# A change to a kernel

A Trainium2 kernel in raw Bass. Each change is traced through the code before it is run; then its result is given, and at the end why.

## The inputs

From the reference program:

~~~python
kernel_name = 'mk_prb_d1_jaxref_r4_10bb3b'
~~~

The reference program's inputs, by name, type and shape:

~~~text
L0_attn_x: float32 [1, 4096, 256]
L0_attn_W_in: float32 [256, 768]
L0_attn_b_in: float32 [768]
L0_attn_k0: float32 [1, 256, 128]
L0_attn_k1: float32 [1, 256, 128]
L0_attn_gamma: float32 [256]
L0_attn_beta: float32 [256]
L0_attn_W_out: float32 [256, 256]
L0_attn_b_out: float32 [256]
L0_ffn_w_gate: int32 [768, 256]
L0_ffn_w_up: int32 [768, 256]
L0_ffn_w_down: int32 [256, 768]
~~~

## The kernel

This version passes the check below. Parts that the changes do not touch are left out, as marked.

~~~python
from contextlib import ExitStack
import concourse.bass as bass
from concourse import mybir
P = 128
ALU = mybir.AluOpType
ACT = mybir.ActivationFunctionType
F32 = mybir.dt.float32
F16 = mybir.dt.float16
BF16 = mybir.dt.bfloat16
I32 = mybir.dt.int32
U32 = mybir.dt.uint32
AX = mybir.AxisListType
def hyena_ffn_kernel(nc, x, W_in, b_in, k0, k1, gamma, beta, W_out, b_out, w_gate, w_up, w_down, out):
    T, D = x.shape[1], x.shape[2]
    K = k0.shape[2]
    H = w_gate.shape[0]
    NB = T // P
    KD = D // P
    HB = H // P
    CG = 16
    CH = CG // 2
    NG = D // CG
    CR = 32
    NR = D // CR
    CUTS = (0, 4, 12, 20, 28, NB)
    NBATCH = len(CUTS) - 1
    PB = 8
    NPB = NB // PB
    CHUNK = 512
    TPC = CHUNK // P
    NCHUNK = T // CHUNK
    STEPS = NCHUNK * HB
    SG = STEPS // NG
    PAIRS = 3 * HB // 2
    W = 2 * K
    PER_V = D * 2 * W
    EPS = 1e-5
    TINY = 1e-30
    EXPONENT = 0x7F800000
    XN_MAX = 16.0
    TOP = 2.0 ** 15
    KTOP = 2.0 ** 8
    EXACT = 2048.0
# ... lines 44 to 47 left out
    taps_seq = nc.dram_tensor("taps_seq", [2 * PER_V + K], F16, kind="Internal").ap()
    with ExitStack() as ctx:
        def sb(name, shape, dt=F32):
            return ctx.enter_context(nc.sbuf_tensor(name, shape, dt))
        def sem(name):
            return ctx.enter_context(nc.semaphore(name))
        def bank(name):
            return ctx.enter_context(nc.psum_tensor(name, [P, 512], F32))
# ... lines 56 to 64 left out
        wo = sb("wo", [P, 2, KD, D], F16)
# ... lines 66 to 71 left out
        ident32 = sb("ident32", [P, P])
        stats = sb("stats", [P, 8, 6])
# ... lines 74 to 86 left out
        ymax = sb("ymax", [P, NG, NB])
# ... lines 88 to 93 left out
        def borrow(name, flat, n):
            at[name] = at.get(name, 0) + n
            assert at[name] <= flat.shape[1]
            return flat[:, at[name] - n:at[name]]
# ... lines 98 to 117 left out
        ysc = vx_flat[0][:, 0:4 * D].rearrange("p (r d) -> p r d", d=D)
# ... lines 119 to 125 left out
        y_bank = [*bank_p, bank_g, bank_u]
# ... lines 127 to 132 left out
        dve_chain, pool_chain = sem("dve_chain"), sem("pool_chain")
# ... lines 134 to 145 left out
        unit_ready, unit_tp, unit_h, unit_l = sem("unit_ready"), sem("unit_tp"), sem("unit_h"), sem("unit_l")
# ... lines 147 to 151 left out
        lo_copied, c_added, y1_ready, y1h_ready, y1l_ready, y2_ready = (
            sem("lo_copied"), sem("c_added"), sem("y1_ready"), sem("y1h_ready"), sem("y1l_ready"), sem("y2_ready"))
        gate_mm, up_mm, sg_ready, h_ready, hh_ready, hl_ready, down_mm, folded = (
            sem("gate_mm"), sem("up_mm"), sem("sg_ready"), sem("h_ready"), sem("hh_ready"), sem("hl_ready"),
            sem("down_mm"), sem("folded"))
        wo_max, wo_tp, wo_rm, wo_all, wo_ready = sem("wo_max"), sem("wo_tp"), sem("wo_rm"), sem("wo_all"), sem("wo_ready")
        st_ready, ysc_ready, y_tp, yh_ready, yl_ready, out_mm, out_ready = (
            sem("st_ready"), sem("ysc_ready"), sem("y_tp"), sem("yh_ready"), sem("yl_ready"), sem("out_mm"), sem("out_ready"))
        out_stored = sem("out_stored")
        def c(i, n=1):
            return cst[:, i:i + n]
        C_MAX, C_REC, C_POW, C_SC = 0, 3, 6, 9
        C_GS, C_HS, C_FS, C_T = 12, 13, 14, 15
        C_OP, C_OM, C_OS = 16, 17, 18
        def col(ap, i):
            return ap[:, i:i + 1]
        def pair_src(q):
            if q < HB:
                return gu_int[:, 2 * q:2 * q + 2, :], c(C_SC + q // (HB // 2))
            j = q - HB
            return wd_int[:, :, j * D:(j + 1) * D], c(C_SC + 2)
        def pair_dst(q, e):
            if q < HB:
                return wgu[:, e, :, 2 * q * P:2 * (q + 1) * P]
            j = q - HB
            return wd[:, e, 2 * j:2 * j + 2, :]
        def batch_of(b):
            return max(m for m in range(NBATCH) if CUTS[m] <= b)
        def banks_of(G):
            return None if G >= NG - 2 else NPB * (G // 2 + 1) + 2 * (G % 2)
        block = ctx.enter_context(nc.Block())
        @block.sync
        def _(sp):
            for m in range(NBATCH):
                s = slice(CUTS[m], CUTS[m + 1])
                sp.dma_start(res[:, s, :], x_v[:, s, :]).then_inc(x_loaded[m], 16)
                if m == 1:
                    for h in range(KD):
                        sp.dma_start(kin[:, h, 0, :], k0[0, h * P:(h + 1) * P, :]).then_inc(k_loaded, 16)
                        sp.dma_start(kin[:, h, 1, :], k1[0, h * P:(h + 1) * P, :]).then_inc(k_loaded, 16)
            sp.dma_start(gu_int[:, 0:HB, :], w_gate.rearrange("(u p) d -> p u d", p=P)).then_inc(int_loaded, 16)
            sp.dma_start(gu_int[:, HB:2 * HB, :], w_up.rearrange("(u p) d -> p u d", p=P)).then_inc(int_loaded, 16)
            sp.dma_start(wd_int[:, :, :], w_down.rearrange("(a p) h -> p a h", p=P)).then_inc(int_loaded, 16)
            sp.dma_start(bout[:, :], bass.AP(b_out.tensor, b_out.offset, [[0, P], [1, D]])).then_inc(bout_loaded, 16)
            sp.dma_start(wout[:, :, :], W_out.rearrange("(k p) n -> p k n", p=P)).then_inc(wout_loaded, 16)
            sp.wait_ge(kpad_ready, 2)
            for h in range(KD):
                for v in range(2):
                    dst = bass.AP(taps_seq.tensor, taps_seq.offset + v * PER_V + h * P * 2 * W, [[2 * W, P], [1, 2 * W]])
                    sp.dma_start(dst, kpd[:, h, v, :, :].rearrange("p e w -> p (e w)")).then_inc(kpad_stored, 16)
            tail = bass.AP(taps_seq.tensor, taps_seq.offset + 2 * PER_V, [[K, 1], [1, K]])
            sp.dma_start(tail, kpd[0:1, 0, 0, 0, 0:K]).then_inc(kpad_stored, 16)
            sp.wait_ge(kpad_stored, 16 * 5)
            for G in range(NG):
                for v in range(2):
                    for h in range(2):
                        if G == 0 and v == 0:
                            sp.wait_ge(wql_ready, 2)
                        elif G == 0:
                            sp.wait_ge(unit_ready, HB)
                        else:
                            sp.wait_ge(conv_mm[v], 2 * (G - 1) + h + 1)
                        src = bass.AP(taps_seq.tensor, taps_seq.offset + v * PER_V + (G * CG + h * CH) * 2 * W, [[1, P], [1, CH * 2 * W]])
                        sp.dma_start(bands[:, v, h * CH:(h + 1) * CH, :, :].rearrange("p c e w -> p (c e w)"), src).then_inc(band_loaded[v][h], 16)
            SB = 4
            for i in range(NB // SB):
                sp.wait_ge(out_ready, SB * i + SB)
                sp.dma_start(out_v[:, SB * i:SB * (i + 1), :], res[:, SB * i:SB * (i + 1), :]).then_inc(out_stored, 16)
            sp.wait_ge(out_stored, 16 * (NB // SB))
        @block.tensor
        def _(pe):
            def mm(o, w, m, start, stop):
                return nc.tensor.matmul(o, w, m, start=start, stop=stop, skip_group_check=True)
# ... lines 225 to 241 left out
            def project_x1(b):
                pe.wait_ge(xr_ready, b + 1)
                if b >= 4 and b % 2 == 0:
                    pe.wait_ge(x1_ready, b - 2)
                o = bank_c[(b // 2) % 2][:, (b % 2) * D:(b % 2 + 1) * D]
                n = 0
                for e, f in ((0, 0), (1, 0), (0, 1)):
                    for k in range(KD):
                        last = mm(o, xr[:, b % 4, 2 * e + k, :], wq[:, f, k, D:2 * D], n == 0, n == 5)
                        n += 1
                last.then_inc(x1_mm, 1)
            def project(n, b):
                r = n // NPB
                o = bank_p[n % 2][:, (b % PB) * 2 * CR:(b % PB + 1) * 2 * CR].rearrange("p (i c) -> p i c", i=2)
                i = 0
                for e, f in ((0, 0), (1, 0), (0, 1)):
                    for k in range(KD):
                        w = wq[:, f, k, :].rearrange("p (i c) -> p i c", i=3)[:, 0:3:2, r * CR:(r + 1) * CR]
                        last = mm(o, xT[:, 2 * e + k, b * P:(b + 1) * P], w, i == 0, i == 5)
                        i += 1
                return last
            def transpose_pair(q):
                pe.wait_ge(unit_ready, q + 1)
                if q > 0:
                    pe.wait_ge(unit_l, q)
                for k in range(2):
                    for r in range(2):
                        last = nc.tensor.transpose(w_bank[:, (2 * k + r) * P:(2 * k + r + 1) * P], unit_f[:, r, k * P:(k + 1) * P], ident32[:, :])
                last.then_inc(unit_tp, 1)
            def beta_weights():
                pe.wait_ge(bbc_ready, 1)
                for i in range(2):
                    for k in range(KD):
                        last = mm(bank_p[i][:, 0:half], bbc[:, k, :], win[:, k, i * half:(i + 1) * half], k == 0, k == KD - 1)
                last.then_inc(beta_mm, 1)
            def scale_columns():
                pe.wait_ge(scl_ready, 1)
                for i in range(6):
                    last = mm(w_bank[:, i:i + 1], scl[:, i * P:(i + 1) * P], ident32[:, 0:1], True, True)
                last.then_inc(sdg_mm, 1)
            def first_stage(b):
                if b < NB:
                    transpose_x(b)
                if b == 2:
                    beta_weights()
                if b == 3:
                    scale_columns()
                if b == 4:
                    pe.wait_ge(wqh_ready, 2)
                    pe.wait_ge(wql_ready, 2)
                if b == 11:
                    pe.wait_ge(pm_ready, 1)
                    nc.tensor.transpose(w_bank[:, 0:P], pmw[:, :], ident32[:, :]).then_inc(pm_tp, 1)
                if b == 13:
                    pe.wait_ge(rm_ready, 1)
                    mm(w_bank[:, 0:4], ones[:, :], dgm[:, 0:4], True, True).then_inc(max_mm, 1)
                p = b - 4
                if p >= 0:
                    project_x1(p)
                    if p == 0:
                        pe.wait_ge(bin_ready, 1)
                    if p % PB == 0 and p // PB >= 2:
                        pe.wait_ge(proj_ev, p // PB - 1)
                    last = project(p // PB, p)
                    if p % PB == PB - 1:
                        last.then_inc(proj_mm, 1)
                if b >= 16 and b % 2 == 0 and (b - 16) // 2 < PAIRS:
                    transpose_pair((b - 16) // 2)
            def ffn_part(n, i, general):
                h = n % HB
                tok = slice(n // HB * CHUNK, (n // HB + 1) * CHUNK)
                terms = [(0, 0), (1, 0)] + ([(0, 1)] if general else [])
                if i < 8:
                    o, u, free, done = ((bank_g, h, sg_ready, gate_mm), (bank_u, HB + h, h_ready, up_mm))[i // 4]
                    if i % 4 == 0 and n > 0:
                        pe.wait_ge(free, n)
                    steps = [(e, f, k) for e, f in terms for k in range(KD)]
                    per = len(steps) / 4
                    for j in range(int(i % 4 * per), int((i % 4 + 1) * per)):
                        e, f, k = steps[j]
                        last = mm(o[:, :], wgu[:, f, k, u * P:(u + 1) * P], xT[:, 2 * e + k, tok], j == 0, j == len(steps) - 1)
                    if i % 4 == 3:
                        last.then_inc(done, 1)
                elif n >= 2:
                    down_part(n - 2, i - 8, general)
            def down_part(n, i, general):
                h = n % HB
                if i == 0:
                    pe.wait_ge(hh_ready, n + 1)
                    pe.wait_ge(hl_ready, n + 1)
                    if h == 0 and n > 0:
                        pe.wait_ge(folded, 2 * (n // HB))
                terms = [(0, 0), (1, 0)] + ([(0, 1)] if general else [])
                t = i // 2
                o = bank_d[t // 2][:, (t % 2) * D:(t % 2 + 1) * D]
                for j in ((0,) if i % 2 == 0 else range(1, len(terms))):
                    e, f = terms[j]
                    last = mm(o, hhl[:, n % 3, e, t * P:(t + 1) * P], wd[:, f, h, :], h == 0 and j == 0 and t % 2 == 0,
                              h == HB - 1 and j == len(terms) - 1)
                if i == 7:
                    last.then_inc(down_mm, 1)
            def ffn_step(n, general):
                for i in range(16):
                    ffn_part(n, i, general)
            def convolve(G, v):
                for i in range(CG):
                    conv_channel(G, v, i)
            def convolve_beside(G, v, n, general):
                for i in range(CG):
                    conv_channel(G, v, i)
                    ffn_part(n, i, general)
            def project_beside(banks, n, general):
                for i in range(16):
                    for j in (2 * i, 2 * i + 1) if banks is not None and i < 8 else ():
                        m = banks + j // PB
                        if j % PB == 0:
                            pe.wait_ge(proj_ev, m - 1)
                        last = project(m, PB * (m % NPB) + j % PB)
                        if j % PB == PB - 1:
                            last.then_inc(proj_mm, 1)
                    ffn_part(n, i, general)
            def conv_channel(G, v, i):
                r, g = divmod(G, 2)
                if i % CH == 0:
                    pe.wait_ge(band_loaded[v][i // CH], 16 * (G + 1))
                if v == 0 and i == 0:
                    if g == 0:
                        pe.wait_ge(vh_ready, NPB * (r + 1))
                        pe.wait_ge(vl_ready, NPB * (r + 1))
                    if G == 0:
                        pe.wait_ge(x1_ready, NB)
                if v == 1 and i == 0:
                    pe.wait_ge(y1h_ready, G + 1)
                    pe.wait_ge(y1l_ready, G + 1)
                half_unit = 4 * G + 2 * v + i // CH
                if i % CH == 0 and half_unit >= 2:
                    pe.wait_ge(c_added, half_unit - 1)
                src = vhl[:, r % 2, :, g * CG + i, :] if v == 0 else y1hl[:, :, i, :]
                o = bank_c[i // CH][:, (i % CH) * 2 * NB:(i % CH + 1) * 2 * NB].rearrange("p (e b) -> p e b", e=2)
                T0 = [bands[:, v, i, f, (1 - v) * P:(2 - v) * P] for f in range(2)]
                T1 = [bands[:, v, i, f, v * P:(v + 1) * P] for f in range(2)]
                mm(o, T0[0], src, True, False)
                mm(o[:, :, 1:NB], T1[0], src[:, :, 0:NB - 1], False, False)
                mm(o[:, 0, 1:NB], T1[1], src[:, 0, 0:NB - 1], False, False)
                last = mm(o[:, 0, :], T0[1], src[:, 0, :], False, True)
                if i % CH == CH - 1:
                    last.then_inc(conv_mm[v], 1)
            def find_wo_max():
                pe.wait_ge(proj_ev, NPB * NR - 1)
                pe.wait_ge(wo_max, 1)
                nc.tensor.transpose(bank_p[0][:, 0:P], pmw[:, :], ident32[:, :]).then_inc(wo_tp, 1)
            def spread_wo_max():
                pe.wait_ge(wo_rm, 1)
                mm(bank_p[0][:, 0:4], ones[:, :], dgm[:, 0:4], True, True).then_inc(wo_all, 1)
            def body(general):
                for b in range(FORK, NB + 4):
                    first_stage(b)
                pe.wait_ge(unit_h, PAIRS)
                pe.wait_ge(unit_l, PAIRS)
                for G in range(NG):
                    if G == NG - 2:
                        find_wo_max()
                    if G == 0:
                        ffn_step(0, general)
                        convolve(0, 0)
                    else:
                        convolve_beside(G, 0, SG * G, general)
                    if G == NG - 2:
                        spread_wo_max()
                    project_beside(banks_of(G), SG * G + 1, general)
                    if G < NG - 1:
                        convolve_beside(G, 1, SG * G + 2, general)
                    else:
                        convolve(G, 1)
                        ffn_step(SG * G + 2, general)
                for n in (STEPS - 2, STEPS - 1):
                    for i in range(8):
                        down_part(n, i, general)
            FORK = 17
            for b in range(FORK):
                first_stage(b)
            pe.wait_ge(ffn_consts, 1)
            general = pe.value_load(flag[0:1, 0:1], min_val=0, max_val=1)
            with pe.If(general > 0):
                body(True)
            with pe.Else():
                body(False)
            def transpose_y(b):
                pe.wait_ge(ysc_ready, b + 1)
                if b >= 4:
                    pe.wait_ge(yl_ready, b - 3)
                for k in range(KD):
                    last = nc.tensor.transpose(y_bank[b % 4][:, k * P:(k + 1) * P], ysc[:, b % 4, k * P:(k + 1) * P], ident32[:, :])
                last.then_inc(y_tp, 1)
            def project_out(b):
                pe.wait_ge(yh_ready, b + 1)
                pe.wait_ge(yl_ready, b + 1)
                if b >= 4:
                    pe.wait_ge(out_ready, b - 3)
                elif b == 2:
                    pe.wait_ge(folded, 2 * NCHUNK)
                o = o_bank[b % 4][:, 0:D]
                n = 0
                for e, f in ((0, 0), (1, 0), (0, 1)):
                    for k in range(KD):
                        last = mm(o, yT[:, b % 4, 2 * e + k, :], wo[:, f, k, :], n == 0, n == 5)
                        n += 1
                last.then_inc(out_mm, 1)
            pe.wait_ge(wo_ready, 1)
            pe.wait_ge(y2_ready, 2 * NG)
            for b in range(NB + 2):
                if b < NB:
                    transpose_y(b)
                if b >= 2:
                    project_out(b - 2)
        @block.scalar
        def _(act):
            for dst, src, s in (
                (win[:, :, :], W_in.rearrange("(k p) n -> p k n", p=P), win_loaded),
                *((gb[:, i, k:k + 1], a[k * P:(k + 1) * P].rearrange("(p o) -> p o", o=1), gb_loaded)
                  for i, a in enumerate((gamma, beta)) for k in range(KD)),
# ... lines 463 to 471 left out
            def normalise(b):
                if b in CUTS:
                    act.wait_ge(r_ready, batch_of(b) + 1)
                if b >= 4:
                    act.wait_ge(x_tp, b - 3)
                nc.scalar.activation(xn[:, b % 4, :], res[:, b, :], ACT.Identity, bias=col(nmr, b), scale=col(r1, b)).then_inc(xn_ready, 1)
            def round_x(b):
                act.wait_ge(x_tp, b + 1)
                nc.scalar.copy(xT[:, 0:KD, b * P:(b + 1) * P],
                               x_bank[b % 3][:, 0:D].rearrange("p (k t) -> p k t", k=KD)).then_inc(xh_ready, 1)
            def reverse_x(b):
                act.wait_ge(xl_ready, b + 1)
                if b >= 4:
                    act.wait_ge(x1_mm, b - 3)
                nc.scalar.copy(xr[:, b % 4, :, ::-1], xT[:, :, b * P:(b + 1) * P]).then_inc(xr_ready, 1)
            def round_v(n):
                r, m = divmod(n, NPB)
                act.wait_ge(vx_ready, n + 1)
                nc.scalar.copy(vhl[:, r % 2, 0, :, PB * m:PB * (m + 1)], vx[:, r % 2, 0, :, PB * m:PB * (m + 1)]).then_inc(vh_ready, 1)
            def round_pair(q):
                act.wait_ge(unit_tp, q + 1)
                nc.scalar.copy(pair_dst(q, 0), w_bank[:, :].rearrange("p (k t) -> p k t", k=2)).then_inc(unit_h, 1)
            normalise(0)
            normalise(1)
            for b in range(NB + 6):
# ... lines 497 to 508 left out
                if b >= 13 and (b - 13) % PB == 0:
                    round_v((b - 13) // PB)
            def silu(n):
                act.wait_ge(gate_mm, n + 1)
                if n >= 2:
                    act.wait_ge(hl_ready, n - 1)
                nc.scalar.activation(sgh[:, n % 2, :], bank_g[:, :], ACT.Silu, scale=c(C_GS)).then_inc(sg_ready, 1)
            def round_h(n):
                act.wait_ge(h_ready, n + 1)
                if n >= 3:
                    act.wait_ge(down_mm, n - 2)
                nc.scalar.copy(hhl[:, n % 3, 0, :], sgh[:, n % 2, :]).then_inc(hh_ready, 1)
            def copy_lo(G, v, h):
                act.wait_ge(conv_mm[v], 2 * G + h + 1)
                if 4 * G + 2 * v >= 2:
                    act.wait_ge(c_added, 4 * G + 2 * v + h - 1)
                o = bank_c[h][:, :].rearrange("p (c e b) -> p e c b", e=2, b=NB)
                nc.scalar.copy(conv_lo[:, h, :, :], o[:, 1, :, :]).then_inc(lo_copied, 1)
            def round_y1(G):
                act.wait_ge(y1_ready, 2 * (G + 1))
                if G > 0:
                    act.wait_ge(conv_mm[1], 2 * G)
                nc.scalar.activation(y1hl[:, 0, :, :], y1f[:, :, :], ACT.Copy, scale=Y1_SCALE).then_inc(y1h_ready, 1)
            act.wait_ge(ffn_consts, 1)
            act.wait_ge(kpad_stored, 16 * 5)
            for G in range(NG):
                silu(SG * G)
                copy_lo(G, 0, 0)
                round_h(SG * G)
                copy_lo(G, 0, 1)
                round_y1(G)
                silu(SG * G + 1)
                round_h(SG * G + 1)
                if banks_of(G) is not None:
                    round_v(banks_of(G))
                if G < NG - 1:
                    silu(SG * G + 2)
                if banks_of(G) is not None:
                    round_v(banks_of(G) + 1)
                copy_lo(G, 1, 0)
                if G < NG - 1:
                    round_h(SG * G + 2)
                copy_lo(G, 1, 1)
            silu(STEPS - 1)
            round_h(STEPS - 1)
            def scale_y(b):
                if b >= 4:
                    act.wait_ge(y_tp, b - 3)
                nc.scalar.activation(ysc[:, b % 4, :], x1y2[:, :, b:b + 1].rearrange("p c o -> p (c o)"), ACT.Copy,
                                     scale=col(st[:, 0, :], b)).then_inc(ysc_ready, 1)
            def round_y(b):
                act.wait_ge(y_tp, b + 1)
                if b >= 4:
                    act.wait_ge(out_mm, b - 3)
                o = y_bank[b % 4][:, 0:D]
                nc.scalar.copy(yT[:, b % 4, 0:KD, :], o.rearrange("p (k t) -> p k t", k=KD)).then_inc(yh_ready, 1)
            act.wait_ge(st_ready, 1)
            for b in range(NB + 2):
                if b < NB:
                    scale_y(b)
                if b >= 2:
                    round_y(b - 2)
        @block.vector
        def _(dve):
            chain = [0]
            def link(ins):
                chain[0] += 1
                ins.then_inc(dve_chain, 1)
                dve.wait_ge(dve_chain, chain[0])
            def power_of_two(dst, src, scale):
                link(nc.vector.tensor_scalar(dst, src, TINY, None, ALU.max))
                link(nc.vector.reciprocal(dst, dst))
                link(nc.vector.tensor_scalar(dst.bitcast(U32), dst.bitcast(U32), EXPONENT, None, ALU.bitwise_and))
                return nc.vector.tensor_scalar(dst, dst, scale, None, ALU.mult)
            def layernorm_stats(m):
                dve.wait_ge(x_loaded[m], 16)
                for b in range(CUTS[m], CUTS[m + 1]):
                    last = nc.vector.bn_stats(stats[:, b - CUTS[m], :], res[:, b, :])
                link(last)
                for b in range(CUTS[m], CUTS[m + 1]):
                    last = nc.vector.bn_aggr(mv[:, b, :], stats[:, b - CUTS[m], :])
                last.then_inc(stats_ready, 1)
            def split_x(b):
                dve.wait_ge(xh_ready, b + 1)
                if b in CUTS:
                    s = slice(b, CUTS[batch_of(b) + 1])
                    nc.vector.tensor_copy(r2r[:, s], x_bank[b % 3][:, D:D + s.stop - s.start]).then_inc(r2r_ready, 1)
                nc.vector.tensor_tensor(xT[:, KD:2 * KD, b * P:(b + 1) * P], x_bank[b % 3][:, 0:D].rearrange("p (k t) -> p k t", k=KD),
                                        xT[:, 0:KD, b * P:(b + 1) * P], ALU.subtract).then_inc(xl_ready, 1)
            def evict_x1(b):
                dve.wait_ge(x1_mm, b + 1 if b % 2 else b + 2)
                if b == 0:
                    dve.wait_ge(bias_ready, 1)
                if b in CUTS:
                    dve.wait_ge(r2r_ready, batch_of(b) + 1)
                o = bank_c[(b // 2) % 2][:, (b % 2) * D:(b % 2 + 1) * D]
                nc.vector.scalar_tensor_tensor(out=x1y2[:, :, b:b + 1].rearrange("p c o -> p (c o)"), in0=o, scalar=col(r2r, b),
                                               in1=bias[:, D:2 * D], op0=ALU.mult, op1=ALU.add).then_inc(x1_ready, 1)
            def scale_bank(n):
                r, m = divmod(n, NPB)
                dve.wait_ge(proj_mm, n + 1)
                blocks = slice(PB * m, PB * (m + 1))
                r2b = bass.AP(r2.tensor, r2.offset + PB * m, [r2.ap[0], [0, 2 * CR], [1, PB]])
                nc.vector.tensor_tensor(vx[:, r % 2, :, :, blocks].rearrange("p i c b -> p (i c) b"),
                                        bank_p[n % 2][:, :].rearrange("p (b c) -> p c b", b=PB), r2b, ALU.mult).then_inc(proj_ev, 1)
            def split_pair(q):
                dve.wait_ge(unit_h, q + 1)
                nc.vector.tensor_tensor(pair_dst(q, 1), w_bank[:, :].rearrange("p (k t) -> p k t", k=2), pair_dst(q, 0),
                                        ALU.subtract).then_inc(unit_l, 1)
            def column_scales():
                dve.wait_ge(norm_mm, 1)
# ... lines 620 to 630 left out
            def split_input_weights():
                for k in range(KD):
                    dve.wait_ge(wqh_ready, k + 1)
                    nc.vector.tensor_tensor(wq[:, 1, k, :], wgm[:, k, :], wq[:, 0, k, :], ALU.subtract).then_inc(wql_ready, 1)
            def input_bias():
                dve.wait_ge(beta_mm, 1)
                for i in range(2):
                    cols = slice(i * half, (i + 1) * half)
                    last = nc.vector.tensor_tensor(bin_row[:, cols], bank_p[i][:, 0:half], bin_row[:, cols], ALU.add)
                last.then_inc(bin_ready, 1)
            def ffn_constants():
# ... lines 642 to 655 left out
                link(nc.vector.tensor_reduce(c(C_T), c(C_MAX, 3), AX.X, ALU.max))
                nc.vector.tensor_scalar(flag[:, :], c(C_T), EXACT, None, ALU.is_gt).then_inc(ffn_consts, 1)
            layernorm_stats(0)
            dve.wait_ge(gb_loaded, 16 * 2 * KD)
# ... lines 660 to 675 left out
            for b in range(1, NB + 7):
# ... lines 677 to 697 left out
                if b == 12:
                    dve.wait_ge(pm_tp, 1)
                    link(nc.vector.tensor_reduce(c(C_T), w_bank[:, 0:P], AX.X, ALU.max))
                    nc.vector.tensor_scalar(dgm[:, :], ident32[:, :], c(C_T), None, ALU.mult).then_inc(rm_ready, 1)
                if b == 14:
                    ffn_constants()
                if b >= 18 and b % 2 == 0 and (b - 18) // 2 < PAIRS:
                    split_pair((b - 18) // 2)
            def hidden(n):
                dve.wait_ge(sg_ready, n + 1)
                dve.wait_ge(up_mm, n + 1)
                nc.vector.scalar_tensor_tensor(out=sgh[:, n % 2, :], in0=bank_u[:, :], scalar=c(C_HS), in1=sgh[:, n % 2, :],
                                               op0=ALU.mult, op1=ALU.mult).then_inc(h_ready, 1)
            def split_h(n):
                dve.wait_ge(hh_ready, n + 1)
                nc.vector.tensor_tensor(hhl[:, n % 3, 1, :], sgh[:, n % 2, :], hhl[:, n % 3, 0, :], ALU.subtract).then_inc(hl_ready, 1)
            def fold(chunk):
                dve.wait_ge(down_mm, HB * (chunk + 1))
                dve.wait_ge(bout_added, TPC * (chunk + 1))
                for a in range(2):
                    tiles = res[:, TPC * chunk + 2 * a:TPC * chunk + 2 * a + 2, :].rearrange("p b d -> p (b d)")
                    nc.vector.scalar_tensor_tensor(out=tiles, in0=bank_d[a][:, :], scalar=c(C_FS), in1=tiles,
                                                   op0=ALU.mult, op1=ALU.add).then_inc(folded, 1)
            def add_halves(G, v, h):
                dve.wait_ge(lo_copied, 4 * G + 2 * v + h + 1)
                if v == 0 and G > 0:
                    dve.wait_ge(y2_ready, 2 * (G - 1) + h + 1)
                o = bank_c[h][:, :].rearrange("p (c e b) -> p e c b", e=2, b=NB)
                nc.vector.tensor_tensor(y1f[:, h * CH:(h + 1) * CH, :], o[:, 0, :, :], conv_lo[:, h, :, :], ALU.add).then_inc(c_added, 1)
            def split_y1(G):
                dve.wait_ge(y1h_ready, G + 1)
                nc.vector.scalar_tensor_tensor(out=y1hl[:, 1, :, :], in0=y1f[:, :, :], scalar=Y1_SCALE, in1=y1hl[:, 0, :, :],
                                               op0=ALU.mult, op1=ALU.subtract).then_inc(y1l_ready, 1)
            def token_max(G):
                dve.wait_ge(y2_ready, 2 * (G + 1))
                return nc.vector.tensor_reduce(ymax[:, G, :], x1y2[:, G * CG:(G + 1) * CG, :].rearrange("p c b -> p b c"),
                                               AX.X, ALU.max, apply_absolute_value=True)
            def output_scales():
                link(nc.vector.tensor_tensor(qch[:, :], sdg[:, 0:2], sdg[:, 2:4], ALU.mult))
                link(nc.vector.tensor_scalar(qch[:, :], qch[:, :], Y1_SCALE, None, ALU.mult))
                link(nc.vector.tensor_tensor(qch[:, :], qch[:, :], sdg[:, 4:6], ALU.mult))
                link(nc.vector.tensor_tensor(qch[:, :], qch[:, :], kmax[:, 1, :, 0], ALU.mult))
                link(nc.vector.tensor_tensor(qch[:, :], qch[:, :], kmax[:, 1, :, 1], ALU.mult))
                link(nc.vector.reciprocal(qch[:, :], qch[:, :]))
            def output_weights():
                dve.wait_ge(wout_loaded, 16)
                for k in range(KD):
                    last = nc.vector.tensor_scalar(wout[:, k, :], wout[:, k, :], col(qch, k), None, ALU.mult)
                link(last)
            def output_maxima():
                nc.vector.tensor_reduce(pmw[:, 0:1], wout[:, :, :].rearrange("p k n -> p (k n)"), AX.X, ALU.max,
                                        apply_absolute_value=True).then_inc(wo_max, 1)
            def diagonal_of_maxima():
                dve.wait_ge(wo_tp, 1)
                link(nc.vector.tensor_reduce(c(C_T), bank_p[0][:, 0:P], AX.X, ALU.max))
                nc.vector.tensor_scalar(dgm[:, :], ident32[:, :], c(C_T), None, ALU.mult).then_inc(wo_rm, 1)
            def split_output_weights():
                dve.wait_ge(wo_all, 1)
                link(nc.vector.tensor_copy(c(C_OM), bank_p[0][:, 0:1]))
                link(power_of_two(c(C_OS), c(C_OM), TOP / 8))
                for k in range(KD):
                    last = nc.vector.tensor_scalar(wout[:, k, :], wout[:, k, :], c(C_OS), None, ALU.mult)
                link(last)
                link(nc.vector.tensor_copy(wo[:, 0, :, :], wout[:, :, :]))
                nc.vector.tensor_tensor(wo[:, 1, :, :], wout[:, :, :], wo[:, 0, :, :], ALU.subtract).then_inc(wo_ready, 1)
            for G in range(NG):
                if G == NG - 2:
                    diagonal_of_maxima()
                if G > 0:
                    token_max(G - 1)
                add_halves(G, 0, 0)
                hidden(SG * G)
                split_h(SG * G)
                add_halves(G, 0, 1)
                split_y1(G)
                if banks_of(G) is not None:
                    scale_bank(banks_of(G))
                hidden(SG * G + 1)
                split_h(SG * G + 1)
                if G >= 2 and G % 2 == 0:
                    fold(G // 2 - 1)
                if banks_of(G) is not None:
                    scale_bank(banks_of(G) + 1)
                if G == NG - 8:
                    output_scales()
                if G == NG - 6:
                    output_weights()
                if G == NG - 4:
                    output_maxima()
                if G == NG - 1:
                    split_output_weights()
                add_halves(G, 1, 0)
                if G < NG - 1:
                    hidden(SG * G + 2)
                    split_h(SG * G + 2)
                add_halves(G, 1, 1)
            earlier = stats[:, :, :].rearrange("p n s -> p (n s)")[:, 0:NB]
            link(nc.vector.tensor_reduce(earlier, ymax[:, 0:NG - 1, :].rearrange("p g b -> p b g"), AX.X, ALU.max))
            hidden(STEPS - 1)
            link(token_max(NG - 1))
            dve.wait_ge(bout_added, NB)
            link(nc.vector.tensor_tensor(st[:, 2, :], earlier, ymax[:, NG - 1, :], ALU.max))
            link(power_of_two(st[:, 0, :], st[:, 2, :], TOP))
            nc.vector.tensor_scalar(st[:, 1, :], st[:, 0, :], c(C_OS), None, ALU.mult).then_inc(st_ready, 1)
            split_h(STEPS - 1)
            dve.wait_ge(st_ready, 1)
            link(nc.vector.reciprocal(st[:, 1, :], st[:, 1, :]))
            def split_y(b):
                dve.wait_ge(yh_ready, b + 1)
                o = y_bank[b % 4][:, 0:D]
                nc.vector.tensor_tensor(yT[:, b % 4, KD:2 * KD, :], o.rearrange("p (k t) -> p k t", k=KD), yT[:, b % 4, 0:KD, :],
                                        ALU.subtract).then_inc(yl_ready, 1)
            def finish(b):
                dve.wait_ge(out_mm, b + 1)
                o = o_bank[b % 4][:, 0:D]
                nc.vector.scalar_tensor_tensor(out=res[:, b, :], in0=o, scalar=col(st[:, 1, :], b), in1=res[:, b, :],
                                               op0=ALU.mult, op1=ALU.add).then_inc(out_ready, 1)
            for b in range(NB + 3):
                if b < NB:
                    split_y(b)
                if b == 1:
                    fold(NCHUNK - 1)
                    dve.wait_ge(folded, 2 * NCHUNK)
                if b >= 3:
                    finish(b - 3)
        @block.gpsimd
        def _(pool):
            chain = [0]
            def link(ins):
                chain[0] += 1
                ins.then_inc(pool_chain, 1)
                pool.wait_ge(pool_chain, chain[0])
# ... lines 830 to 840 left out
            def layernorm_scales(m):
# ... lines 842 to 847 left out
                link(nc.gpsimd.tensor_tensor(nmr[:, s], mean, r1[:, s], ALU.mult))
                nc.gpsimd.tensor_scalar(nmr[:, s], nmr[:, s], -1.0, None, ALU.mult).then_inc(r_ready, 1)
                link(nc.gpsimd.tensor_tensor(ls0[:, s], var, r1[:, s], ALU.mult))
                link(nc.gpsimd.tensor_tensor(ls0[:, s], ls0[:, s], r1[:, s], ALU.mult))
                link(nc.gpsimd.tensor_scalar(ls0[:, s], ls0[:, s], EPS, None, ALU.add))
                nc.gpsimd.tensor_tensor(r2[:, s], ls0[:, s], half_power, ALU.pow).then_inc(r2_ready, 1)
            def add_bias(n):
                r, m = divmod(n, NPB)
                pool.wait_ge(proj_ev, n + 1)
                tile = vx[:, r % 2, :, :, PB * m:PB * (m + 1)]
                row = bias[:, :]
                off = bass.AP(row.tensor, row.offset + r * CR, [row.ap[0], [2 * D, 2], [1, CR], [0, PB]])
                nc.gpsimd.tensor_tensor(tile, tile, off, ALU.add).then_inc(vx_ready, 1)
            def split_v(n):
                r, m = divmod(n, NPB)
                blocks = slice(PB * m, PB * (m + 1))
                pool.wait_ge(vh_ready, n + 1)
                nc.gpsimd.tensor_tensor(vhl[:, r % 2, 1, :, blocks], vx[:, r % 2, 0, :, blocks], vhl[:, r % 2, 0, :, blocks],
                                        ALU.subtract).then_inc(vl_ready, 1)
            def pair(q):
                src, s = pair_src(q)
                if q > 0:
                    pool.wait_ge(unit_tp, q)
                nc.gpsimd.tensor_scalar(unit_f[:, :, :], src, s, None, ALU.mult).then_inc(unit_ready, 1)
            def taps():
                pool.wait_ge(kscale_ready, 1)
# ... lines 874 to 883 left out
            def residual(b):
                pool.wait_ge(xn_ready, b + 1)
                link(nc.gpsimd.tensor_scalar(res[:, b, :], res[:, b, :], col(r1p, b), col(nmr, b), ALU.mult, ALU.add))
                nc.gpsimd.tensor_tensor(res[:, b, :], res[:, b, :], bout[:, :], ALU.add).then_inc(bout_added, 1)
# ... lines 888 to 911 left out
            def gate_1(G, h):
                chans = slice(h * CH, (h + 1) * CH)
                pool.wait_ge(c_added, 4 * G + h + 1)
                nc.gpsimd.tensor_tensor(y1f[:, chans, :], y1f[:, chans, :], x1y2[:, G * CG + h * CH:G * CG + (h + 1) * CH, :],
                                        ALU.mult).then_inc(y1_ready, 1)
            def gate_2(G, h):
                r, g = divmod(G, 2)
                pool.wait_ge(c_added, 4 * G + 2 + h + 1)
                nc.gpsimd.tensor_tensor(x1y2[:, G * CG + h * CH:G * CG + (h + 1) * CH, :], y1f[:, h * CH:(h + 1) * CH, :],
                                        vx[:, r % 2, 1, g * CG + h * CH:g * CG + (h + 1) * CH, :], ALU.mult).then_inc(y2_ready, 1)
            for G in range(NG):
                if G > 0 and banks_of(G - 1) is not None:
                    for i in range(2):
                        residual(TPC * ((G - 1) // 2 + 1) + 2 * ((G - 1) % 2) + i)
                gate_1(G, 0)
                gate_1(G, 1)
                if banks_of(G) is not None:
                    add_bias(banks_of(G))
                    split_v(banks_of(G))
                    add_bias(banks_of(G) + 1)
                    split_v(banks_of(G) + 1)
                gate_2(G, 0)
                gate_2(G, 1)
_INS = ["L0_attn_x", "L0_attn_W_in", "L0_attn_b_in", "L0_attn_k0", "L0_attn_k1", "L0_attn_gamma", "L0_attn_beta",
        "L0_attn_W_out", "L0_attn_b_out", "L0_ffn_w_gate", "L0_ffn_w_up", "L0_ffn_w_down"]
def kernel(**inputs):
# ... lines 938 to 942 left out
    for name in _INS:
        a = np.ascontiguousarray(inputs[name])
        arrays[f"in_{name}"] = a
        args.append(nc.dram_tensor(f"in_{name}", a.shape, mybir.dt.from_np(a.dtype), kind="ExternalInput").ap())
    out = nc.dram_tensor("out_0", arrays["in_L0_attn_x"].shape, F32, kind="ExternalOutput").ap()
# ... lines 948 to 951 left out
~~~

## The check

Each version is built for the chip and then run in the instruction-level simulator with its race detector on. The run must end, and the outputs must be finite and agree with the reference within bounds. A version can fail by a data race, a semaphore race, a deadlock, NaN or inf, wrong values, a read of memory that it has not written, or a refusal by the build. The simulator fills memory that was never written with NaN and refuses most reads of bytes that still belong to an earlier tile.

## Change 1, to the kernel above

~~~diff
--- before.py
+++ after.py
@@ -31,6 +31,7 @@
     NCHUNK = T // CHUNK
     STEPS = NCHUNK * HB
     SG = STEPS // NG
+    LATE = 2
     PAIRS = 3 * HB // 2
     W = 2 * K
     PER_V = D * 2 * W
@@ -308,6 +309,8 @@
                 if b >= 16 and b % 2 == 0 and (b - 16) // 2 < PAIRS:
                     transpose_pair((b - 16) // 2)
             def ffn_part(n, i, general):
+                if n < 0:
+                    return
                 h = n % HB
                 tok = slice(n // HB * CHUNK, (n // HB + 1) * CHUNK)
                 terms = [(0, 0), (1, 0)] + ([(0, 1)] if general else [])
@@ -343,21 +346,25 @@
             def ffn_step(n, general):
                 for i in range(16):
                     ffn_part(n, i, general)
-            def convolve(G, v):
-                for i in range(CG):
-                    conv_channel(G, v, i)
             def convolve_beside(G, v, n, general):
                 for i in range(CG):
                     conv_channel(G, v, i)
                     ffn_part(n, i, general)
+            def convolve_ahead(G, v, n, general):
+                for i in range(8):
+                    conv_channel(G, v, 2 * i)
+                    conv_channel(G, v, 2 * i + 1)
+                    ffn_part(n, i, general)
+                for i in range(8, 16):
+                    ffn_part(n, i, general)
             def project_beside(banks, n, general):
                 for i in range(16):
-                    for j in (2 * i, 2 * i + 1) if banks is not None and i < 8 else ():
-                        m = banks + j // PB
-                        if j % PB == 0:
+                    if banks is not None:
+                        m = banks + i // PB
+                        if i % PB == 0:
                             pe.wait_ge(proj_ev, m - 1)
-                        last = project(m, PB * (m % NPB) + j % PB)
-                        if j % PB == PB - 1:
+                        last = project(m, PB * (m % NPB) + i % PB)
+                        if i % PB == PB - 1:
                             last.then_inc(proj_mm, 1)
                     ffn_part(n, i, general)
             def conv_channel(G, v, i):
@@ -396,27 +403,41 @@
             def body(general):
                 for b in range(FORK, NB + 4):
                     first_stage(b)
-                pe.wait_ge(unit_h, PAIRS)
-                pe.wait_ge(unit_l, PAIRS)
                 for G in range(NG):
+                    n = SG * G - LATE
                     if G == NG - 2:
                         find_wo_max()
-                    if G == 0:
-                        ffn_step(0, general)
-                        convolve(0, 0)
+                    if G < NG - 2:
+                        convolve_beside(G, 0, n, general)
                     else:
-                        convolve_beside(G, 0, SG * G, general)
+                        convolve_ahead(G, 0, n, general)
                     if G == NG - 2:
                         spread_wo_max()
-                    project_beside(banks_of(G), SG * G + 1, general)
+                    project_beside(banks_of(G), n + 1, general)
+                    if G == 0:
+                        pe.wait_ge(unit_h, PAIRS)
+                        pe.wait_ge(unit_l, PAIRS)
                     if G < NG - 1:
-                        convolve_beside(G, 1, SG * G + 2, general)
+                        convolve_beside(G, 1, n + 2, general)
                     else:
-                        convolve(G, 1)
-                        ffn_step(SG * G + 2, general)
-                for n in (STEPS - 2, STEPS - 1):
-                    for i in range(8):
-                        down_part(n, i, general)
+                        convolve_ahead(G, 1, n + 2, general)
+                for n in range(STEPS - LATE, STEPS):
+                    ffn_step(n, general)
+                for i in range(8):
+                    down_part(STEPS - 2, i, general)
+                pe.wait_ge(wo_ready, 1)
+                pe.wait_ge(y2_ready, 2 * NG)
+                transpose_y(0)
+                transpose_y(1)
+                for i in range(8):
+                    down_part(STEPS - 1, i, general)
+            def transpose_y(b):
+                pe.wait_ge(ysc_ready, b + 1)
+                if b >= 4:
+                    pe.wait_ge(yl_ready, b - 3)
+                for k in range(KD):
+                    last = nc.tensor.transpose(y_bank[b % 4][:, k * P:(k + 1) * P], ysc[:, b % 4, k * P:(k + 1) * P], ident32[:, :])
+                last.then_inc(y_tp, 1)
             FORK = 17
             for b in range(FORK):
                 first_stage(b)
@@ -426,20 +447,13 @@
                 body(True)
             with pe.Else():
                 body(False)
-            def transpose_y(b):
-                pe.wait_ge(ysc_ready, b + 1)
-                if b >= 4:
-                    pe.wait_ge(yl_ready, b - 3)
-                for k in range(KD):
-                    last = nc.tensor.transpose(y_bank[b % 4][:, k * P:(k + 1) * P], ysc[:, b % 4, k * P:(k + 1) * P], ident32[:, :])
-                last.then_inc(y_tp, 1)
             def project_out(b):
                 pe.wait_ge(yh_ready, b + 1)
                 pe.wait_ge(yl_ready, b + 1)
                 if b >= 4:
                     pe.wait_ge(out_ready, b - 3)
-                elif b == 2:
-                    pe.wait_ge(folded, 2 * NCHUNK)
+                elif b >= 2:
+                    pe.wait_ge(folded, 2 * NCHUNK - 3 + b)
                 o = o_bank[b % 4][:, 0:D]
                 n = 0
                 for e, f in ((0, 0), (1, 0), (0, 1)):
@@ -447,13 +461,10 @@
                         last = mm(o, yT[:, b % 4, 2 * e + k, :], wo[:, f, k, :], n == 0, n == 5)
                         n += 1
                 last.then_inc(out_mm, 1)
-            pe.wait_ge(wo_ready, 1)
-            pe.wait_ge(y2_ready, 2 * NG)
-            for b in range(NB + 2):
+            for b in range(2, NB + 2):
                 if b < NB:
                     transpose_y(b)
-                if b >= 2:
-                    project_out(b - 2)
+                project_out(b - 2)
         @block.scalar
         def _(act):
             for dst, src, s in (
@@ -531,26 +542,45 @@
                 nc.scalar.activation(y1hl[:, 0, :, :], y1f[:, :, :], ACT.Copy, scale=Y1_SCALE).then_inc(y1h_ready, 1)
             act.wait_ge(ffn_consts, 1)
             act.wait_ge(kpad_stored, 16 * 5)
+            def ffn(n, ops):
+                for op in ops:
+                    if n >= 0:
+                        op(n)
             for G in range(NG):
-                silu(SG * G)
-                copy_lo(G, 0, 0)
-                round_h(SG * G)
+                n = SG * G - LATE
+                if G < NG - 2:
+                    ffn(n, [silu])
+                    copy_lo(G, 0, 0)
+                else:
+                    copy_lo(G, 0, 0)
+                    ffn(n, [silu])
                 copy_lo(G, 0, 1)
-                round_y1(G)
-                silu(SG * G + 1)
-                round_h(SG * G + 1)
+                if G < NG - 2:
+                    ffn(n, [round_h])
+                    round_y1(G)
+                else:
+                    round_y1(G)
+                    ffn(n, [round_h])
+                ffn(n + 1, [silu, round_h])
                 if banks_of(G) is not None:
                     round_v(banks_of(G))
                 if G < NG - 1:
-                    silu(SG * G + 2)
+                    silu(n + 2)
+                    copy_lo(G, 1, 0)
+                else:
+                    copy_lo(G, 1, 0)
+                    silu(n + 2)
                 if banks_of(G) is not None:
                     round_v(banks_of(G) + 1)
-                copy_lo(G, 1, 0)
                 if G < NG - 1:
-                    round_h(SG * G + 2)
-                copy_lo(G, 1, 1)
+                    round_h(n + 2)
+                    copy_lo(G, 1, 1)
+                else:
+                    copy_lo(G, 1, 1)
+                    round_h(n + 2)
+            silu(STEPS - 2)
+            round_h(STEPS - 2)
             silu(STEPS - 1)
-            round_h(STEPS - 1)
             def scale_y(b):
                 if b >= 4:
                     act.wait_ge(y_tp, b - 3)
@@ -563,11 +593,13 @@
                 o = y_bank[b % 4][:, 0:D]
                 nc.scalar.copy(yT[:, b % 4, 0:KD, :], o.rearrange("p (k t) -> p k t", k=KD)).then_inc(yh_ready, 1)
             act.wait_ge(st_ready, 1)
-            for b in range(NB + 2):
+            scale_y(0)
+            round_h(STEPS - 1)
+            scale_y(1)
+            for b in range(2, NB + 2):
                 if b < NB:
                     scale_y(b)
-                if b >= 2:
-                    round_y(b - 2)
+                round_y(b - 2)
         @block.vector
         def _(dve):
             chain = [0]
@@ -751,57 +783,81 @@
                 dve.wait_ge(wo_tp, 1)
                 link(nc.vector.tensor_reduce(c(C_T), bank_p[0][:, 0:P], AX.X, ALU.max))
                 nc.vector.tensor_scalar(dgm[:, :], ident32[:, :], c(C_T), None, ALU.mult).then_inc(wo_rm, 1)
-            def split_output_weights():
+            def scale_output_weights():
                 dve.wait_ge(wo_all, 1)
                 link(nc.vector.tensor_copy(c(C_OM), bank_p[0][:, 0:1]))
                 link(power_of_two(c(C_OS), c(C_OM), TOP / 8))
                 for k in range(KD):
                     last = nc.vector.tensor_scalar(wout[:, k, :], wout[:, k, :], c(C_OS), None, ALU.mult)
                 link(last)
+            def split_output_weights():
                 link(nc.vector.tensor_copy(wo[:, 0, :, :], wout[:, :, :]))
                 nc.vector.tensor_tensor(wo[:, 1, :, :], wout[:, :, :], wo[:, 0, :, :], ALU.subtract).then_inc(wo_ready, 1)
+            earlier = stats[:, :, :].rearrange("p n s -> p (n s)")[:, 0:NB]
             for G in range(NG):
+                n = SG * G - LATE
                 if G == NG - 2:
                     diagonal_of_maxima()
-                if G > 0:
+                if G == NG - 1:
+                    link(token_max(G - 1))
+                elif G > 0:
                     token_max(G - 1)
                 add_halves(G, 0, 0)
-                hidden(SG * G)
-                split_h(SG * G)
-                add_halves(G, 0, 1)
-                split_y1(G)
+                if G < NG - 2:
+                    if n >= 0:
+                        hidden(n)
+                    add_halves(G, 0, 1)
+                else:
+                    add_halves(G, 0, 1)
+                    hidden(n)
+                if G >= 3 and G % 2 == 1:
+                    fold((G - 3) // 2)
+                if G < NG - 2:
+                    if n >= 0:
+                        split_h(n)
+                    split_y1(G)
+                else:
+                    split_y1(G)
+                    split_h(n)
                 if banks_of(G) is not None:
                     scale_bank(banks_of(G))
-                hidden(SG * G + 1)
-                split_h(SG * G + 1)
-                if G >= 2 and G % 2 == 0:
-                    fold(G // 2 - 1)
+                if n + 1 >= 0:
+                    hidden(n + 1)
                 if banks_of(G) is not None:
                     scale_bank(banks_of(G) + 1)
+                if n + 1 >= 0:
+                    split_h(n + 1)
                 if G == NG - 8:
                     output_scales()
                 if G == NG - 6:
                     output_weights()
                 if G == NG - 4:
                     output_maxima()
+                if G == NG - 2:
+                    scale_output_weights()
                 if G == NG - 1:
                     split_output_weights()
+                    nc.vector.tensor_reduce(earlier, ymax[:, 0:NG - 1, :].rearrange("p g b -> p b g"), AX.X, ALU.max)
                 add_halves(G, 1, 0)
                 if G < NG - 1:
-                    hidden(SG * G + 2)
-                    split_h(SG * G + 2)
-                add_halves(G, 1, 1)
-            earlier = stats[:, :, :].rearrange("p n s -> p (n s)")[:, 0:NB]
-            link(nc.vector.tensor_reduce(earlier, ymax[:, 0:NG - 1, :].rearrange("p g b -> p b g"), AX.X, ALU.max))
-            hidden(STEPS - 1)
+                    hidden(n + 2)
+                    split_h(n + 2)
+                    add_halves(G, 1, 1)
+                else:
+                    add_halves(G, 1, 1)
+                    hidden(n + 2)
             link(token_max(NG - 1))
+            split_h(STEPS - 3)
+            hidden(STEPS - 2)
             dve.wait_ge(bout_added, NB)
             link(nc.vector.tensor_tensor(st[:, 2, :], earlier, ymax[:, NG - 1, :], ALU.max))
             link(power_of_two(st[:, 0, :], st[:, 2, :], TOP))
             nc.vector.tensor_scalar(st[:, 1, :], st[:, 0, :], c(C_OS), None, ALU.mult).then_inc(st_ready, 1)
-            split_h(STEPS - 1)
+            split_h(STEPS - 2)
+            hidden(STEPS - 1)
             dve.wait_ge(st_ready, 1)
             link(nc.vector.reciprocal(st[:, 1, :], st[:, 1, :]))
+            split_h(STEPS - 1)
             def split_y(b):
                 dve.wait_ge(yh_ready, b + 1)
                 o = y_bank[b % 4][:, 0:D]
@@ -817,7 +873,6 @@
                     split_y(b)
                 if b == 1:
                     fold(NCHUNK - 1)
-                    dve.wait_ge(folded, 2 * NCHUNK)
                 if b >= 3:
                     finish(b - 3)
         @block.gpsimd
@@ -927,8 +982,8 @@
                 gate_1(G, 1)
                 if banks_of(G) is not None:
                     add_bias(banks_of(G))
+                    add_bias(banks_of(G) + 1)
                     split_v(banks_of(G))
-                    add_bias(banks_of(G) + 1)
                     split_v(banks_of(G) + 1)
                 gate_2(G, 0)
                 gate_2(G, 1)
~~~

### Trace

**Step 1. The hunks in order.**
- Constants: `LATE = 2`.
- PE `ffn_part`: early return for n < 0.
- PE: `convolve` is replaced by `convolve_ahead`. `project_beside` spreads its 16 projections over 16 parts (bank_p, `proj_ev`, `proj_mm`).
- PE `body`: FFN steps run two later. The `unit_h`/`unit_l` waits move behind the first projection phase. The tail gets `ffn_step(46)`, `ffn_step(47)`, `down_part(46)`, two y transposes and `down_part(47)`.
- PE: `transpose_y` moves. `project_out` waits on `folded` at b = 2 and 3.
- ACT: `silu`/`round_h`/`copy_lo`/`round_y1` are reordered, with a new tail around `scale_y`.
- DVE: `hidden`/`split_h`/`fold` are reordered. The wo split is in two functions, `earlier` is computed inside G = 15, and the tail is new. One `folded` wait is gone.
- Pool: second `add_bias` goes before the first `split_v`.

**Step 2. Sizes.** `CUTS` and the band indices fit NB = 32. D = 256, KD = 2, NG = 16, NR = 8, NPB = 4, NCHUNK = 8. Three steps per G give SG = 3, HB = 6, STEPS = 48, PAIRS = 9. `banks_of` yields 4, 6, ..., 30, then None for G = 14, 15.

**Step 3. Is every step run once?** n = 3G-2. G = 0 gives -2, -1, 0; G = 7 gives 19, 20, 21; G = 15 gives 43, 44, 45; the tail adds 46, 47. `down_part(n-2)` reaches 45 in `ffn_step(47)`, then 46 and 47 are explicit. ACT: silu to 45, then 46, 47; `round_h` to 46, then 47 after `scale_y(0)`. DVE: hidden to 45, split to 44 in the loop, then split 45, hidden 46, split 46, hidden 47, split 47. Folds: G = 3, 5, ..., 15 give chunks 0..6; chunk 7 is in the tail. All counts close.

**Step 4. Does conv before the unit waits touch unfinished data?** Conv writes `bank_c` after `x1_ready` 32, and projection writes bank_p. ACT's `copy_lo(0,0,0)` writes `conv_lo`; ACT has earlier passed `round_pair(8)`, whose `unit_tp` 9 implies `unit_ready` 9. DVE reaches `add_halves(0,0,0)` only after its own `split_pair(8)`. The first FFN write, `ffn_part(0,0)`, follows `pe.wait_ge(unit_l, PAIRS)`. Thus even a buffer shared with `unit_f` or the integer weights is drained. Closed.

**Step 5. Middle trip, G = 3 (n = 7, banks 10, 11).** PE: conv v=0 beside step 7, containing down(5), which needs hh/hl 6 from G = 2. DVE: add(3,0,0), hidden(7), add(3,0,1), then `fold(0)` waits `down_mm` 6. Down(5) is in this very phase and waits on nothing DVE does later. `bout_added` 4 is covered: residuals 4..7 run at Pool G = 1, 2, and tile count continues in order. Down(6) waits `folded` 2 in the next phase, after the fold. No cycle, and bank_d is not overwritten early.

**Step 6. sgh and hhl slots.** silu(7), silu(8), silu(9) need `hl_ready` 6, 7, 8. Splits 5 and 6 are in G = 2, and split 7 precedes hidden(8) on DVE. round_h(9) waits `down_mm` 7, meaning down(6), in step 8. These are satisfied by earlier work.

**Step 7. Projection banks.** `project_beside(10, ...)` waits `proj_ev` 9 at i = 0 and 10 at i = 8, so the bank's former content was scaled. `scale_bank(10)` and `scale_bank(11)` write vx slot 0 (r = 2). Its old reader gate_2(1) is covered by `y2_ready` in add_halves. Pool's add_bias(11) waits `proj_ev` 12. DVE reaches it after hidden(8), which needs silu(8). ACT then passes round_v(10), already freed by add_bias(10). split_v(10) and round_v(11) follow; nothing earlier waits on split_v(10). Closed.

**Step 8. G = 14 order.** PE `find_wo_max` waits `proj_ev` 31 and `wo_max` from G = 12. DVE's diagonal waits `wo_tp`. Spread follows step 40 on PE, and step 40 needs only hidden(39) and split 38. ACT: copy_lo, silu(40), copy_lo, round_y1, round_h(40). DVE: both adds, hidden(40), split_y1, split_h(40). These match. `scale_output_weights` waits `wo_all` after split_h(41), whose step is after the spread. bank_p[0] has no other user then.

**Step 9. G = 15.** `link(token_max(14))` needs `y2_ready` 30, from `c_added` 60, already done in G = 14. `fold(6)` needs down(41), inside step 43, before any PE wait on split_y1(15). Channel 8 of `convolve_ahead(15,1,...)` needs `c_added` 62, the second v=0 add. ACT copy_lo(15,1,0), silu(45), copy_lo(15,1,1), round_h(45) against DVE's two adds then hidden(45): consistent.

**Step 10. Is `earlier` read stale?** The reduce has no link. `link(token_max(NG - 1))` follows on DVE before `st[:, 2, :]` reads it. The Trainium skill describes VectorE as a strict FIFO queue, and the linked later instruction's completion covers the earlier one. Its input ymax row 14 is linked; `stats` holds 48 columns, 32 used. Rests on that link.

**Step 11. Tail deadlock.** PE step 46 needs sg/h 46 and hl 45; step 47 needs sg/h 47 and hl 46. DVE does split 45, hidden 46, st_ready, split 46, hidden 47. ACT's silu(47) needs hl 46, then it waits `st_ready`, which DVE gives before needing silu(47). round_h(47) needs hidden(47) and `down_mm` 45. transpose_y(0), (1) need `ysc_ready` 2, after round_h(47); DVE's split_h(47) needs no y transpose. Down(47) follows and fold(7) gets `down_mm` 48. split_y(0), (1) before it need round_y(0), (1), which need `y_tp` 2, already issued. Runs through.

**Step 12. Tail banks and memory.** transpose_y(0), (1) write bank_p[0], [1]; `wo_ready` follows the last DVE reads. transpose_y(2) writes bank_g: `ysc_ready` 3 follows silu(47) on ACT. transpose_y(3) writes bank_u: hidden(47) precedes round_h(47), already awaited by down(47). `ysc` lies in vx slot 0, last read by gate_2(13). The place of `yT` is left out; round_y(0) no longer follows down(47), whose reads are `hhl` slot 2 and `wd`. No printed line puts yT there.

**Step 13. Removed `folded` wait.** project_out(2) waits 15, project_out(3) waits 16. It also waits `yl_ready` 3, and split_y(2) follows fold(7) on DVE, so either order of bank_d inside `o_bank` is covered. finish(28) rereads res written by fold(7), but waits `out_mm` 29, after PE passed `folded` 16. finish(0) touches tile 0 only. Ordered.

**Step 14. Names.** `transpose_y` is defined before `body(True)` is called, and both branches issue the same increments. `n` is passed as an argument everywhere. Every moved operand keeps its engine and memory.

**Step 15. Weighing.** No count, bank or slot fails. The riskiest new access is transpose_y before down(47), closed by `pe.wait_ge(wo_ready, 1)` and the ysc waits; the placement of `yT` remains unprinted. The forecast is that the version passes.

Verdict before the run: it passes the check (chance of passing: 86 in 100).

### Result

The version passed the check. It also gave the right result on a Trainium2 chip.

## Why change 1 passed

A near version failed with a data race:

~~~text
RaceCondition: Single-core race (core 0)
READ(wo) without proper synchronization with prior op WRITE(wo) which is DVE instruction #439, but this READ is only synchronized with DVE instructions through #437.
Prior Instruction I-13075 : DVE TensorCopy out=[dt.float16@wo_set:[[1024, 128], [1, 512]]] in=[dt.float32@wout_set:[[512, 128], [1, 512]]]  update:S[dve_chain]++1
Current Instruction I-13077 : DVE TensorTensor wait:S[dve_chain]>=49 out=[dt.float16@wo_set+512:[[1024, 128], [1, 512]]] in=[dt.float32@wout_set:[[512, 128], [1, 512]], dt.float16@wo_set:[[1024, 128], [1, 512]]] op=AluOpType.subtract  update:S[wo_ready]++1
~~~

From that version to this one:

~~~diff
--- before.py
+++ after.py
@@ -799,6 +799,8 @@
                 if G == NG - 2:
                     diagonal_of_maxima()
-                if G > 0:
-                    last = token_max(G - 1)
+                if G == NG - 1:
+                    link(token_max(G - 1))
+                elif G > 0:
+                    token_max(G - 1)
                 add_halves(G, 0, 0)
                 if G < NG - 2:
@@ -836,5 +838,4 @@
                 if G == NG - 1:
                     split_output_weights()
-                    link(last)
                     nc.vector.tensor_reduce(earlier, ymax[:, 0:NG - 1, :].rearrange("p g b -> p b g"), AX.X, ALU.max)
                 add_halves(G, 1, 0)
~~~

The fragile place is the `ymax` row that `token_max(14)` writes and the new reduce into `earlier` reads on the same engine. The VectorE skill page says that DRAIN does not make a same-engine read-after-write safe and that a semaphore does. Here `link(token_max(G - 1))` stands where the instruction is issued, so its increment and its wait take the next chain value together. `link(token_max(NG - 1))` later covers the reduce before `earlier` is read.

The near version kept `last = token_max(G - 1)` and called `link(last)` only after `split_output_weights()`. The call put the increment on the already emitted `token_max`, while `chain[0]` rose only at the late call. In the instruction stream `dve_chain` therefore ran one ahead of the count through the output-weight split. The wait `S[dve_chain]>=49`, meant for the TensorCopy into `wo`, could be met without that copy. The message says exactly this: the copy is #439, while the reading TensorTensor is synchronised only through #437.

The rule, from the code's `link` and the message, is that a counted wait on such a chain protects its producer only if the value cannot be reached without the increment of that producer or of a later compute instruction on its engine. The near version on a chip: not run.

The trace in hindsight. Step 10 decided it with "Its input ymax row 14 is linked", though it did not test that increment and count are taken at the same place. Step 5 gives the wrong ground where it says "`bout_added` 4 is covered: residuals 4..7 run at Pool G = 1, 2"; those residuals do run there, but they are not the tiles that `fold(0)` needs. `fold(0)` touches tiles 0 to 3, and the loop's residuals cover tiles 4 to 31, so the first four increments come from left-out lines. Step 12 also rested on unprinted placement, that of `yT`. The pass settles these doubts for the simulator, and the separate chip run gave the right result.

To carry over. When a helper both attaches a semaphore increment and advances a local count, check that it is called where the instruction is issued; called later on a saved instruction, it makes every counted wait in between one increment too weak.
